# A change to a kernel

A Trainium2 kernel in raw Bass. Each change is traced through the code before it is run; then its result is given, and at the end why.

## The inputs

The reference program's inputs, by name, type and shape:

~~~text
L0_attn_x: float32 [16, 1024, 256]
L0_attn_Wq: float32 [128, 128]
L0_attn_Wk: float32 [128, 128]
L0_attn_Wv: float32 [128, 128]
L0_attn_Wo: float32 [256, 128]
L0_attn_bo: float32 [256]
L0_ffn_cn_w1: float32 [256, 256]
L0_ffn_cn_b1: float32 [256]
L0_ffn_cn_w2: float32 [256, 128]
L0_ffn_cn_b2: float32 [128]
L0_ffn_cn_w3: float32 [128, 64]
L0_ffn_cn_b3: float32 [64]
L0_ffn_cn_w4: float32 [64, 1]
L0_ffn_cn_b4: float32 [1]
L0_ffn_gc_w1: float32 [256, 128]
L0_ffn_gc_b1: float32 [128]
L0_ffn_gc_w2: float32 [128, 64]
L0_ffn_gc_b2: float32 [64]
L0_ffn_gc_w3: float32 [64, 1]
L0_ffn_gc_b3: float32 [1]
L0_ffn_adaptive_range: float32 [1]
~~~

## The kernel

This version passes the check below. Parts that the changes do not touch are left out, as marked.

~~~python
import itertools
from contextlib import ExitStack
import concourse.bass as bass
from concourse import mybir
F32 = mybir.dt.float32
BF16 = mybir.dt.bfloat16
ACT = mybir.ActivationFunctionType
ALU = mybir.AluOpType
AX = mybir.AxisListType
P = 128
BANK = 512
EPS = 1e-5
# ... lines 13 to 16 left out
NT = 8
NH = 2
TPH = 4
# ... lines 20 to 24 left out
ROWS = DH * len(TERMS)
MROWS = 3
SUM_PARTS = 2
SUM_ROWS = H * SUM_PARTS
LAID = 16 * (2 * H + NH)
LAY_AFTER = 6
LAYERS = ((1, 0, 0), (1, 0, 1), (2, 0, 0), (1, 1, 0), (3, 0, 0), (1, 1, 1), (4, 0, 0), (2, 1, 0), (3, 1, 0), (4, 1, 0))
CYCLE = len(LAYERS)
BEATS = 3 * CYCLE
# ... lines 34 to 43 left out
RING = 3
SPARE = 2
# ... lines 46 to 55 stand in the diff
GLOBAL = (0, 3, 5)
TWIST0, UPDATE0, TWIST1, UPDATE1 = 6, 7, 9, 10
SHIFT = 30
# ... lines 59 to 65 stand in the diff
    HP = H // 2
    SCALE = 1.0 / float(E // H) ** 0.5
    MU = 2 * 2 * TPH
    assert (S, E, D // H) == (1024, 256, DH)
    x_dram = a["x"].rearrange("n (p t) e -> n p t e", p=P)
    out_dram = a["out"].rearrange("n (p t) e -> n p t e", p=P)
    with ExitStack() as ctx:
        def sb(name, shape, dt=F32):
            return ctx.enter_context(nc.sbuf_tensor(name, shape, dt))
        def sem(name):
            return ctx.enter_context(nc.semaphore(name))
# ... lines 77 to 79 left out
        x_in = sb("x_in", [P, NT, E])
        x_sb = sb("x_sb", [P, NT, E])
# ... lines 82 to 85 left out
        couple = sb("couple", [P, 4, BANK])
# ... lines 87 to 92 left out
        y_sb = sb("y_sb", [P, NT, E])
        proj_sb = [sb(f"proj{h}", [P, BANK])[:, :] for h in range(2)]
        rest_sb = [sb(f"rest{h}", [P, BANK])[:, :] for h in range(2)]
        state = sb("state", [P, 2, 2, S])
# ... lines 97 to 105 left out
        b4, gb3, ar = sb("b4", [P, 1]), sb("gb3", [P, 1]), sb("ar", [P, 1])
        b4_half, gb3_half = sb("b4_half", [P, 1]), sb("gb3_half", [P, 1])
        ones = sb("ones", [P, P])
        ident = sb("ident", [P, P])
        sign = sb("sign", [P, 1])
        tenth = sb("tenth", [P, 1])
        ar_token = sb("ar_token", [P, 1])
        ar_global = sb("ar_global", [P, 1])
        shift = [sb(f"shift{k}", [P, 1]) for k in range(2)]
        warm = sb("warm", [P, 1])
        max_parts = sb("max_parts", [P, 2, 2, MU])
        max_all = sb("max_all", [P, MU])
        max_rest = sb("max_rest", [P, MU])
# ... lines 119 to 128 stand in the diff
        hg1, hg2, tg = sb("hg1", [P, 1]), sb("hg2", [D // 2, 1]), sb("tg", [P, 1])
# ... lines 130 to 135 stand in the diff
        heads_laid, sums_laid = sem("heads_laid"), [sem(f"sums_laid{h}") for h in range(NH)]
        scores_done, pv_done = sem("scores_done"), sem("pv_done")
        max_done = [sem(f"max_done{i}") for i in range(2)]
# ... lines 139 to 166 stand in the diff
            "p (j n) -> p j n", j=4)]
        ones_rows = lambda side: k_rows[64 * side + 32:64 * side + 64, :, :, :].rearrange(
            "p s h n -> p (s h n)").bitcast(F32)
        def valid(b):
            return 0 <= b < N
# ... lines 172 to 197 left out
        def bank_of(evacuated, count):
            return banks[place[evacuated.name, count]]
        def track(b):
            return (1, 0) if b == N - 1 else (0, b)
# ... lines 202 to 207 left out
        def layer_end(b, cycle, l):
# ... lines 209 to 214 stand in the diff
            def max_units(done, upto):
# ... lines 216 to 299 left out
            load(gb3[:, :], a["gb3"].partition_broadcast(P))
# ... lines 301 to 309 stand in the diff
            def ending():
                b = N - 1
                lay_heads(b, GROUPS - 1)
                e.wait_ge(norm_act[2], 4 * b)
# ... lines 314 to 331 stand in the diff
                    if valid(b) and n and n % NT == 0:
                        lay_heads(b, n // NT - 1)
                if b == N - 1:
                    ending()
                    break
                for j in range(BEATS):
# ... lines 338 to 344 left out
                    if valid(b) and j == 0:
                        if b:
                            e.wait_ge(norm_act[2], 4 * b)
                            e.wait_ge(mid_stored, 16 * b)
                        e.dma_start(x_sb[:, :, :], x_dram[b]).then_inc(x_loaded, 16)
# ... lines 350 to 355 stand in the diff
        def tensor_program(e):
# ... lines 357 to 371 left out
            def misc_bank(evacuated, count):
                return ring_bank(evacuated, count, REST)
# ... lines 374 to 440 left out
            def turn_state(b, i):
                h, f = i // 2, i % 2
                if f == 0:
                    e.wait_ge(norm_act[2], 4 * b + 2 * h + 2)
                ps = misc_bank(state_ready, 4 * b + i + 1)
                for t in range(h * TPH, (h + 1) * TPH):
# ... lines 447 to 464 stand in the diff
                    ps = misc_bank(g_act, 3 * b + 1)
                    for k in range(2):
                        m = e.matmul(ps[:, 0:1], g1[:, k, :], mean_g[:, k:k + 1], start=(k == 0), stop=(k == 1))
                    m.then_inc(g_done, 1)
                if beat == GLOBAL[1]:
                    e.wait_ge(g_act, 3 * b + 1)
                    ps = misc_bank(g_act, 3 * b + 2)
                    e.matmul(ps[0:D // 2, 0:1], g2[:, :], hg1[:, :], start=True, stop=True).then_inc(g_done, 1)
# ... lines 473 to 510 left out
            def ending():
# ... lines 512 to 514 left out
                for j in range(END_BEATS + 1):
                    for two, at in ((b - 1, j), (b, j - SHIFT)):
                        if 0 <= at < BEATS:
                            cycle, beat = divmod(at, CYCLE)
                            coupling(two, cycle, beat)
# ... lines 520 to 535 stand in the diff
            for h in range(NH):
# ... lines 537 to 545 left out
            for b in range(-1, N):
# ... lines 547 to 570 left out
                for j in range(BEATS):
# ... lines 572 to 578 left out
                    if valid(b + 2):
                        if j in TURN_X:
                            turn_x(b + 2, TURN_X.index(j))
                        if j in PROJECT_QK:
                            i = PROJECT_QK.index(j)
# ... lines 584 to 591 stand in the diff
                                project_out(b, i)
                        if j in STATE:
                            turn_state(b, STATE.index(j))
# ... lines 595 to 597 left out
        def scalar_program(e):
# ... lines 599 to 613 left out
            def normalize(i, dst, src, first, last):
                for t in range(first, last):
                    m = e.activation(dst(t), src(t), ACT.Identity, bias=offset[i][:, t:t + 1],
                                     scale=rstd[i][:, t:t + 1])
                m.then_inc(norm_act[i], 1)
# ... lines 619 to 643 left out
            def take_v(b, h):
# ... lines 645 to 647 left out
                e.activation(v_sb[:, b % 2, h * TPH:(h + 1) * TPH, :, 0:DH],
                             bank_of(v_ready, 2 * b + h + 1).rearrange("p (t h d) -> p t h d", t=TPH, h=H),
                             ACT.Copy).then_inc(v_ready, 1)
            def take_state(b, i):
                h, f = i // 2, i % 2
# ... lines 653 to 669 stand in the diff
                    e.activation(hg1[:, :], bank_of(g_act, 3 * b + 1)[:, 0:1], ACT.Gelu, bias=gb1[:, 0:1]).then_inc(g_act, 1)
                if beat == GLOBAL[1]:
                    e.wait_ge(g_done, 3 * b + 2)
                    e.activation(hg2[:, :], bank_of(g_act, 3 * b + 2)[0:D // 2, 0:1], ACT.Gelu, bias=gb2[:, 0:1]).then_inc(g_act, 1)
                if beat == GLOBAL[2]:
                    e.wait_ge(g_done, 3 * b + 3)
                    if b:
                        e.wait_ge(shift_ready, b)
# ... lines 678 to 687 left out
            def layer_out(b, cycle, l):
# ... lines 689 to 692 left out
                if layer == 1:
                    e.activation(hidden[k][:, 0, 2 * c + m, :], ps, ACT.Gelu, bias=b1[:, m:m + 1]).then_inc(hid_done[k], 1)
                if layer == 2:
                    e.activation(hidden[k][:, 1, c, :], ps, ACT.Gelu, bias=b2[:, 0:1]).then_inc(hid_done[k], 1)
                if layer == 3:
                    e.activation(hidden[k][:, 1, 2 + c, 0:HALF], ps[:, 0:HALF], ACT.Gelu,
                                 bias=b3[:, 0:1]).then_inc(hid_done[k], 1)
                if layer == 4:
                    if cycle:
# ... lines 702 to 709 stand in the diff
                        e.activation(couples[k][:, c, HALF:BANK], layer_bank(b, l, 1)[:, 0:HALF], ACT.Tanh,
                                     bias=b4_half[:, 0:1], scale=0.5).then_inc(hid_done[k], 1)
# ... lines 712 to 718 stand in the diff
                normalize(0, lambda t: x_in[:, t, 0:D], lambda t: x_in[:, t, 0:D], 2 * i, 2 * i + 2)
# ... lines 720 to 731 left out
            def ending():
                b = N - 1
                for j in range(END_BEATS + 1):
                    for two, at in ((b - 1, j), (b, j - SHIFT)):
                        if 0 <= at < BEATS:
                            cycle, beat = divmod(at, CYCLE)
                            layer_out(two, cycle, beat)
# ... lines 739 to 761 stand in the diff
                for n in range(STEPS):
# ... lines 763 to 772 left out
                for j in range(BEATS):
# ... lines 774 to 780 left out
                    if valid(b + 2):
                        for i in range(4):
                            if j == NORM0[i]:
                                if i == 0:
                                    e.wait_ge(rstd_done[0], b + 3)
# ... lines 786 to 791 left out
                        if j in SPLIT:
                            i = SPLIT.index(j)
# ... lines 794 to 807 stand in the diff
                                if i == 0:
                                    e.wait_ge(rstd_done[1], b + 1)
                                normalize(1, lambda t: y_sb[:, t, :], lambda t: y_sb[:, t, :], 2 * i, 2 * i + 2)
                            if j == NORM2[i]:
                                if i == 0:
                                    e.wait_ge(rstd_done[2], b + 1)
# ... lines 814 to 816 left out
        def vector_program(e):
# ... lines 818 to 836 left out
            def row_stats(i, src, first, last):
                for t in range(first, last):
                    m = e.bn_stats(stats[i][:, t, :], src(t))
                if last == NT:
                    m.then_inc(stats_done[i], 1)
            def row_moments(i, b):
                e.wait_ge(stats_done[i], b + 1)
                if b:
                    e.wait_ge(norm_act[i], 4 * b)
                for t in range(NT):
                    m = e.bn_aggr(moments[i][:, t, :], stats[i][:, t, :])
                m.then_inc(moments_done[i], 1)
# ... lines 849 to 862 left out
            def divide(b, h):
                half = feat_h[:, h * BANK:(h + 1) * BANK]
                e.wait_ge(sums_laid[h], 16 * SUM_PARTS * (b + 1))
                e.tensor_tensor(half, half, sums_h[:, h * BANK:(h + 1) * BANK], ALU.mult).then_inc(divided, 1)
            def twist(b, cycle, c):
                k, before = track(b)
                at = 4 * before + 2 * cycle + c
# ... lines 870 to 877 stand in the diff
                k, before = track(b)
                at = 4 * before + 2 * cycle + c
                half = state[:, b % 2, 1, c * BANK:(c + 1) * BANK]
                e.wait_ge(twist_a_done[k], at + 1)
                e.wait_ge(twist_b_done[k], at + 1)
                e.tensor_tensor(half, half, couples[k][:, 3, :], ALU.subtract).then_inc(state_b_done[k], 1)
            def mean(b):
                e.wait_ge(state_ready, 4 * (b + 1))
                e.tensor_tensor(mean_g[:, :], sums[:, :, 0], sums[:, :, 1], ALU.add).then_inc(mean_done, 1)
                e.wait_ge(mean_done, 2 * b + 1)
                e.tensor_scalar(mean_g[:, :], mean_g[:, :], 1.0 / S, None, ALU.mult).then_inc(mean_done, 1)
            def cycles(b, j, last):
                for at in range(last):
                    if j == CYCLE * at + TWIST0:
                        twist(b, at, 0)
                    if j == CYCLE * at + UPDATE0:
                        update(b, at, 0)
                    if j == CYCLE * at + TWIST1:
# ... lines 896 to 906 stand in the diff
                e.tensor_tensor(y_sb[:, rows, :], bank_of(y_taken, 4 * b + i + 1).rearrange("p (u e) -> p u e", u=2),
                                bo[:, :].unsqueeze(1).to_broadcast([P, 2, E]), ALU.add).then_inc(y_taken, 1)
            def stats_y(b, i):
                e.wait_ge(y_taken, 4 * b + i + 1)
                row_stats(1, lambda t: y_sb[:, t, :], 2 * i, 2 * i + 2)
                if i == 3:
# ... lines 913 to 920 stand in the diff
                    m = e.tensor_scalar(dst(t), src(t), rstd[i][:, t:t + 1], offset[i][:, t:t + 1], ALU.mult, ALU.add)
                return m
# ... lines 923 to 941 left out
            def ending():
                b = N - 1
                for j in range(END_BEATS + 1):
# ... lines 945 to 950 left out
                    for h in range(NH):
# ... lines 952 to 985 stand in the diff
            e.memset(max_wide[:, MROWS * MU:P], 0.0)
# ... lines 987 to 998 left out
            for b in range(-1, N):
                if b == -1:
# ... lines 1001 to 1003 left out
                    e.tensor_scalar(g3_all[:, :], ones[0:D // 2, :], g3[:, 0:1], None, ALU.mult)
                    e.tensor_scalar(b4_half[:, :], b4[:, :], 0.5, None, ALU.mult)
# ... lines 1006 to 1011 stand in the diff
                    upto = units_in_step(b, n, 2)
# ... lines 1013 to 1017 left out
                for j in range(BEATS):
                    if valid(b - 1) and j == 0:
                        mean(b - 1)
                    if valid(b + 2) and j in STATS0:
                        i = STATS0.index(j)
                        if i == 0:
                            e.wait_ge(x_in_loaded, 16 * (b + 2))
# ... lines 1025 to 1032 stand in the diff
                        for h in range(NH):
                            if j == DIVIDE[h]:
# ... lines 1035 to 1048 left out
        def gpsimd_program(e):
            taken = [0]
            def finished(instruction):
                taken[0] += 1
                instruction.then_inc(pool_step, 1)
                e.wait_ge(pool_step, taken[0])
# ... lines 1055 to 1068 left out
            def row_rstd(i, b):
                e.wait_ge(moments_done[i], b + 1)
                finished(e.tensor_scalar(rstd[i][:, :], moments[i][:, :, 1], EPS, None, ALU.add))
                finished(e.tensor_tensor(rstd[i][:, :], rstd[i][:, :], minus_half[:, :], ALU.pow))
                finished(e.tensor_scalar(offset[i][:, :], moments[i][:, :, 0], -1.0, None, ALU.mult))
                e.tensor_tensor(offset[i][:, :], offset[i][:, :], rstd[i][:, :], ALU.mult).then_inc(rstd_done[i], 1)
# ... lines 1075 to 1100 left out
            def twist(b, cycle, c):
                k, before = track(b)
                at = 4 * before + 2 * cycle + c
# ... lines 1104 to 1111 stand in the diff
                k, before = track(b)
                at = 4 * before + 2 * cycle + c
                half = state[:, b % 2, 0, c * BANK:(c + 1) * BANK]
                e.wait_ge(twist_a_done[k], at + 1)
                e.wait_ge(twist_b_done[k], at + 1)
                e.tensor_tensor(half, half, couples[k][:, 2, :], ALU.add).then_inc(state_a_done[k], 1)
            def cycles(b, j, last):
                for at in range(last):
                    if j == CYCLE * at + TWIST0:
                        twist(b, at, 0)
                    if j == CYCLE * at + UPDATE0:
                        update(b, at, 0)
                    if j == CYCLE * at + TWIST1:
                        twist(b, at, 1)
                    if j == CYCLE * at + UPDATE1:
                        update(b, at, 1)
            def make_shift(b):
                k, before = track(b)
# ... lines 1130 to 1156 stand in the diff
                    if j == GLOBAL[2]:
# ... lines 1158 to 1189 stand in the diff
                            pattern=[[-1, P]], channel_multiplier=1).then_inc(const_pool, 1)
# ... lines 1191 to 1199 left out
            for b in range(-1, N):
                for n in range(STEPS):
# ... lines 1202 to 1209 stand in the diff
                for j in range(BEATS):
# ... lines 1211 to 1218 stand in the diff
                            row_rstd(0, b + 2)
# ... lines 1220 to 1222 left out
                        if j in PROJECT_QK:
                            i = PROJECT_QK.index(j)
                            split_rest(b + 2, i // 2, i % 2)
# ... lines 1226 to 1236 stand in the diff
                        if j in ADD1:
                            add_rows(b, ADD1.index(j))
# ... lines 1239 to 1286 left out
~~~

## The check

Each version is built for the chip and then run in the instruction-level simulator with its race detector on. The run must end, and the outputs must be finite and agree with the reference within bounds. A version can fail by a data race, a semaphore race, a deadlock, NaN or inf, wrong values, a read of memory that it has not written, or a refusal by the build. The simulator fills memory that was never written with NaN and refuses most reads of bytes that still belong to an earlier tile. The race detector takes semaphore waits and drains, with what follows from them, as order. Queue order serves between TensorE's matmuls and transposes, except in the row-tile case below; on another engine it does not order a compute instruction's write after an earlier compute instruction's read, whatever the distance. It also counts as data races, when nothing orders them, two engines on one PSUM bank and 32-partition quadrant, reads included; two matmuls from different row tiles of one tiling mode into one bank and quadrant; and two Pool instructions in which different Q7 cores both read or both write the same 16 partitions, the cores being counted from each operand's start partition. A wait on an engine's compute instruction covers its earlier compute instructions. Most reads of SBUF or PSUM bytes last written under another tensor's name are refused, padding included.

## Change 1, to the kernel above

~~~diff
--- before.py
+++ after.py
@@ -46,10 +46,12 @@
 REST = 2
 LEAD = 112
 LEAD0 = 60
-LAST_BEAT, LAST_STEP = 27, 1
+RELOAD = 12
+LAY_COUPLING = (8, 11)
+FACTORS, WHOLE, CROSS, KEEP = 2, tuple(range(5, 13)), (13, 14, 15, 16), 18
+STORE, LOAD = 32, 40
 STATS0, ROOT0, NORM0, TURN_X = (0, 1, 2, 3), 3, (5, 6, 7, 8), (8, 9)
 PROJECT_QK, SPLIT, PROJECT_V = (17, 18, 23, 24), (20, 21, 26, 27), (22, 29)
-BACK, STATS3, ROOT3, NORM3, ADD_OUT = (8, 9, 10, 11), (10, 11, 12, 13), 14, (16, 17, 20, 24), 26
 INVERT, DIVIDE, WO, STATS1, ROOT1 = 2, (4, 5), (5, 5, 6, 6), (6, 6, 7, 7), 7
 NORM1, ADD1, STATS2, ROOT2 = (10, 11, 12, 13), (11, 12, 13, 15), (14, 16, 17, 18), 19
 NORM2, STATE = (21, 22, 23, 24), (26, 27, 28, 29)
@@ -59,7 +61,7 @@
 END_BEATS = SHIFT + BEATS
 END_DIVIDE, END_WO, END_Y, END_ROOT1 = (5, 6), (5, 5, 7, 7), (5, 5, 7, 7), 8
 END_NORM1, END_ROOT2, END_NORM2, END_STATE = (14, 14, 15, 16), 18, (20, 20, 21, 21), (24, 25, 26, 27)
-END_BACK, END_STATS3, END_ROOT3, END_NORM3, END_OUT = (32, 32, 34, 34), (33, 34, 34, 35), 38, (40, 41, 42, 43), 42
+END_KEEP, END_FACTORS, END_WHOLE, END_CROSS = 24, 32, 33, 35
 def attention_ffn_program(nc, a):
     N, S, E = a["x"].shape
     D = E // 2
@@ -119,10 +121,17 @@
         max_wide = sb("max_wide", [P, P], BF16)
         max_split = max_wide[:, 0:MROWS * MU].rearrange("p (s j q) -> p s j q", s=2 * 2, j=MROWS)
         max_rows = sb("max_rows", [P, 1, P], BF16)
-        stats = [sb(f"stats{i}", [P, NT, 6]) for i in range(4)]
-        moments = [sb(f"moments{i}", [P, NT, 2]) for i in range(4)]
-        rstd = [sb(f"rstd{i}", [P, NT]) for i in range(4)]
-        offset = [sb(f"offset{i}", [P, NT]) for i in range(4)]
+        stats = [sb(f"stats{i}", [P, NT, (6, 6, 12)[i]]) for i in range(3)]
+        moments = [sb(f"moments{i}", [P, NT, 2]) for i in range(3)]
+        rstd = [sb(f"rstd{i}", [P, NT]) for i in range(3)]
+        offset = [sb(f"offset{i}", [P, NT]) for i in range(3)]
+        kappa = sb("kappa", [P, 2, 3, NT])
+        kept = sb("kept", [P, 2, 4, NT])
+        parts_of_mean = sb("parts_of_mean", [P, 2, NT])
+        factor = sb("factor", [P, 6, NT])
+        scales = sb("scales", [P, 4, NT])
+        ar_third, ar_rest = sb("ar_third", [P, 1]), sb("ar_rest", [P, 1])
+        shift_token = [sb(f"shift_token{k}", [P, 1]) for k in range(2)]
         minus_half = sb("minus_half", [P, NT])
         sums = sb("sums", [P, 2, NH])
         mean_g = sb("mean_g", [P, 2])
@@ -130,6 +139,7 @@
         first_weights, weights_loaded, x_in_loaded = sem("first_weights"), sem("weights_loaded"), sem("x_in_loaded")
         first_loaded = [sem(f"first_loaded{i}") for i in range(4)]
         x_loaded, mid_stored, out_stored = sem("x_loaded"), sem("mid_stored"), sem("out_stored")
+        x_back, kappa_laid = sem("x_back"), [sem(f"kappa_laid{c}") for c in range(2)]
         rows_laid = [[sem(f"rows_laid{i}{g}") for g in range(NG)] for i in range(2)]
         pool_laid = [sem(f"pool_laid{g}") for g in range(NG)]
         max_turned, max_rows_laid = sem("max_turned"), sem("max_rows_laid")
@@ -139,28 +149,28 @@
         ffn_done = [sem(f"ffn_done{k}") for k in range(2)]
         xT_done, qk_done, v_done = sem("xT_done"), sem("qk_done"), sem("v_done")
         wo_done = sem("wo_done")
-        yT_done, fin_done, g_done = sem("yT_done"), sem("fin_done"), sem("g_done")
+        yT_done, g_done = sem("yT_done"), sem("g_done")
         exp_done, heads_evac = sem("exp_done"), sem("heads_evac")
         featx_ready, qk_evac, v_ready = sem("featx_ready"), sem("qk_evac"), sem("v_ready")
-        state_ready, fin_evac = sem("state_ready"), sem("fin_evac")
+        state_ready = sem("state_ready")
         y_taken, mid_done = sem("y_taken"), sem("mid_done")
         g_act = sem("g_act")
         hid_done, coupled = [[sem(f"{name}{k}") for k in range(2)] for name in ("hid_done", "coupled")]
-        norm_act = [sem(f"norm_act{i}") for i in range(4)]
+        norm_act = [sem(f"norm_act{i}") for i in range(3)]
         ones_laid = sem("ones_laid")
         const_dve, max_taken, max_joined = sem("const_dve"), sem("max_taken"), sem("max_joined")
         inverted, divided = sem("inverted"), sem("divided")
         mean_done = sem("mean_done")
         twist_b_done, state_b_done = [[sem(f"{name}{k}") for k in range(2)] for name in ("twist_b_done", "state_b_done")]
-        stats_done = [sem(f"stats_done{i}") for i in range(4)]
-        moments_done = [sem(f"moments_done{i}") for i in range(4)]
+        stats_done = [sem(f"stats_done{i}") for i in range(3)]
+        moments_done = [sem(f"moments_done{i}") for i in range(3)]
         const_pool, pool_step, max_cut = sem("const_pool"), sem("pool_step"), sem("max_cut")
         rest_done, low_done, added1 = sem("rest_done"), sem("low_done"), sem("added1")
-        shift_ready, last_added = sem("shift_ready"), sem("last_added")
+        shift_ready, scales_ready, out_made, moments_kept = (
+            sem("shift_ready"), sem("scales_ready"), sem("out_made"), sem("moments_kept"))
         twist_a_done, state_a_done = [[sem(f"{name}{k}") for k in range(2)] for name in ("twist_a_done", "state_a_done")]
-        end_stats, end_moments, end_rstd = sem("end_stats"), sem("end_moments"), sem("end_rstd")
-        end_norm, end_added, end_stored = sem("end_norm"), sem("end_added"), sem("end_stored")
-        rstd_done = [sem(f"rstd_done{i}") for i in range(4)]
+        end_whole, end_cross, end_added, end_stored = sem("end_whole"), sem("end_cross"), sem("end_added"), sem("end_stored")
+        rstd_done = [sem(f"rstd_done{i}") for i in range(3)]
         hidden = [p_sb, q_rows[:, N % 2, :, :].rearrange("p s n -> p (s n)").bitcast(F32).rearrange(
             "p (i j n) -> p i j n", i=2, j=4)]
         couples = [couple, k_rows[:, N % 2, 0:4, :].rearrange("p s n -> p (s n)").bitcast(F32).rearrange(
@@ -209,6 +219,14 @@
             return BEATS * b + CYCLE * cycle + l + 1
         def end_of(b, cycle, layer, c, m=0):
             return layer_end(b, cycle, LAYERS.index((layer, c, m)))
+        def by_token(tile):
+            return tile.rearrange("p (q t) -> p t q", t=TPH)
+        def other_of(b):
+            return state[:, b % 2, :, :].rearrange("p f (t e) -> p (f t) e", t=TPH)
+        QUARTER = E // 4
+        CROSSING = ((0, 2, ALU.add), (1, 3, ALU.subtract), (2, 0, ALU.subtract), (3, 1, ALU.add))
+        def quarter(tile, first, last, q):
+            return tile[:, first:last, q * QUARTER:(q + 1) * QUARTER]
         def sync_program(e):
             def load(dst, src):
                 e.dma_start(dst, src).then_inc(weights_loaded, 16)
@@ -301,9 +319,28 @@
             load(ar[:, :], a["ar"].partition_broadcast(P))
             def load_x(b):
                 e.wait_ge(xT_done, 2 * b)
-                if valid(b - 5):
-                    e.wait_ge(out_stored, 16 * (b - 4))
+                if valid(b - 4):
+                    e.wait_ge(out_stored, 16 * (b - 3))
                 e.dma_start(x_in[:, :, :], x_dram[b]).then_inc(x_in_loaded, 16)
+            def load_back(b):
+                e.wait_ge(xT_done, 2 * min(b + 4, N))
+                e.wait_ge(mid_stored, 16 * (b + 1))
+                if b:
+                    e.wait_ge(out_stored, 16 * b)
+                e.dma_start(x_in[:, :, :], out_dram[b]).then_inc(x_back, 16)
+            def lay_coupling(b, cycle, c):
+                k, before = track(b)
+                if cycle < 2:
+                    e.wait_ge(coupled[k], 4 * before + 2 * cycle + c + 1)
+                else:
+                    e.wait_ge(hid_done[k], end_of(before, cycle, 4, c))
+                if b >= 2 and cycle == 0:
+                    e.wait_ge(scales_ready, b - 1)
+                e.dma_start(kappa[:, b % 2, cycle, TPH * c:TPH * (c + 1)],
+                            couples[k][0:1, c, :]).then_inc(kappa_laid[c], 16)
+            def store_out(b):
+                e.wait_ge(out_made, b + 1)
+                e.dma_start(out_dram[b], x_in[:, :, :]).then_inc(out_stored, 16)
             load_x(1)
             for g in range(NG):
                 lay_first_rows(g)
@@ -314,18 +351,33 @@
                 e.wait_ge(mid_stored, 16 * b)
                 e.dma_start(x_sb[:, :, :], x_dram[b]).then_inc(x_loaded, 16)
                 lay_sums(b)
+                load_back(b - 1)
+                for cycle in range(3):
+                    for c in range(2):
+                        lay_coupling(b - 1, cycle, c)
+                for cycle in range(3):
+                    for c in range(2):
+                        lay_coupling(b, cycle, c)
+                    if cycle == 0:
+                        store_out(b - 1)
                 for i in range(4):
                     rows = slice(2 * i, 2 * i + 2)
-                    e.wait_ge(end_added, i + 1)
-                    e.dma_start(out_dram[b][:, rows, :], y_sb[:, rows, :]).then_inc(end_stored, 16)
+                    e.wait_ge(end_added, 4 * (i // 2) + 4)
+                    e.dma_start(out_dram[b][:, rows, :], other_of(b - 1)[:, rows, :]).then_inc(end_stored, 16)
             done = 0
             for b in range(-1, N):
-                if valid(b + 2) and b + 2 >= 2:
+                if valid(b + 2) and 2 <= b + 2 < 4:
                     load_x(b + 2)
+                if valid(b - 2):
+                    lay_coupling(b - 2, 2, 1)
                 for n in range(STEPS):
                     upto = units_in_step(b, n, 2)
                     max_units(done, upto)
                     done = max(done, upto)
+                    if valid(b - 2) and n == STORE:
+                        store_out(b - 2)
+                    if valid(b - 2) and valid(b + 2) and n == LOAD:
+                        load_x(b + 2)
                     if 0 <= b < N - 1:
                         for at in range(3 * n // 2, 3 * (n + 1) // 2):
                             lay_row(b + 1, at)
@@ -350,6 +402,13 @@
                     if valid(b) and j == ADD1[3] + 1:
                         e.wait_ge(added1, 4 * (b + 1))
                         e.dma_start(out_dram[b], x_sb[:, :, :]).then_inc(mid_stored, 16)
+                    if valid(b - 1):
+                        if j == RELOAD:
+                            load_back(b - 1)
+                        for cycle in range(3):
+                            for c in range(2):
+                                if j == CYCLE * cycle + LAY_COUPLING[c]:
+                                    lay_coupling(b - 1, cycle, c)
             e.wait_ge(mid_stored, 16 * (N - 1))
             e.wait_ge(out_stored, 16 * (N - 1))
             e.wait_ge(end_stored, 16 * 4)
@@ -447,18 +506,6 @@
                     m = e.transpose(ps[:, t % TPH * P:(t % TPH + 1) * P], y_sb[:, t, f * P:(f + 1) * P],
                                     ident[:, :])
                 m.then_inc(yT_done, 1)
-            def turn_back(b, j):
-                if j % 2 == 0 and b < N - 1:
-                    e.wait_ge(last_added, 2 * b + j // 2 + 1)
-                if j % 2 == 0 and b == N - 1:
-                    e.wait_ge(state_a_done[1], 5 + j // 2)
-                    e.wait_ge(state_b_done[1], 5 + j // 2)
-                ps = misc_bank(fin_evac, 4 * b + j + 1)
-                for u in range(2):
-                    for f in range(2):
-                        m = e.transpose(ps[:, u * E + f * P:u * E + (f + 1) * P],
-                                        state[:, b % 2, f, (2 * j + u) * P:(2 * j + u + 1) * P], ident[:, :])
-                m.then_inc(fin_done, 1)
             def global_net(b, beat):
                 if beat == GLOBAL[0]:
                     e.wait_ge(mean_done, 2 * (b + 1))
@@ -520,16 +567,10 @@
                             if cycle == 0:
                                 global_net(two, beat)
                     for i in range(4):
-                        if j == BACK[i]:
-                            turn_back(b - 2, i)
                         if j == END_WO[i]:
                             project_out(b, i)
                         if j == END_STATE[i]:
                             turn_state(b, i)
-                        if j == END_BACK[i]:
-                            turn_back(b - 1, i)
-                for i in range(4):
-                    turn_back(b, i)
             e.wait_ge(const_pool, 2)
             e.wait_ge(const_dve, 1)
             spare_banks(-2)
@@ -584,8 +625,6 @@
                             project_qk(b + 2, i // 2, i % 2)
                         if j in PROJECT_V:
                             project_v(b + 2, PROJECT_V.index(j))
-                    if valid(b - 2) and j in BACK:
-                        turn_back(b - 2, BACK.index(j))
                     if valid(b):
                         for i in range(4):
                             if j == WO[i]:
@@ -653,17 +692,12 @@
                 e.wait_ge(yT_done, 4 * b + i + 1)
                 if i == 0:
                     if b >= 2:
-                        e.wait_ge(fin_done, 4 * (b - 1))
+                        e.wait_ge(out_made, b - 1)
                     if b:
                         e.wait_ge(mean_done, 2 * b)
-                e.activation(state[:, b % 2, f, h * BANK:(h + 1) * BANK], bank_of(state_ready, 4 * b + i + 1), ACT.Copy,
+                e.activation(by_token(state[:, b % 2, f, h * BANK:(h + 1) * BANK]),
+                             bank_of(state_ready, 4 * b + i + 1).rearrange("p (t q) -> p t q", t=TPH), ACT.Copy,
                              accum_out=sums[:, f, h:h + 1]).then_inc(state_ready, 1)
-            def take_back(b, j):
-                e.wait_ge(fin_done, 4 * b + j + 1)
-                if j == 0 and 0 < b < N - 1:
-                    e.wait_ge(out_stored, 16 * b)
-                e.activation((y_sb if b == N - 1 else x_in)[:, 2 * j:2 * j + 2, :],
-                             bank_of(fin_evac, 4 * b + j + 1).rearrange("p (u e) -> p u e", u=2), ACT.Copy).then_inc(fin_evac, 1)
             def global_net(b, beat):
                 if beat == GLOBAL[0]:
                     e.wait_ge(g_done, 3 * b + 1)
@@ -702,8 +736,8 @@
                         before = 4 * batches + 2 * cycle - 1 + c
                         e.wait_ge(twist_a_done[k], before)
                         e.wait_ge(twist_b_done[k], before)
-                    elif 0 < b < N - 1:
-                        e.wait_ge(last_added, 2 * b - 1 + c)
+                    if b or cycle:
+                        e.wait_ge(kappa_laid[c], 16 * (3 * b + cycle))
                     if b == N - 1:
                         e.activation(couples[k][:, c, 0:HALF], layer_bank(b, l, 0)[:, 0:HALF], ACT.Tanh,
                                      bias=b4_half[:, 0:1], scale=0.5)
@@ -712,7 +746,7 @@
                     else:
                         e.activation(couples[k][:, c, :].rearrange("p (s n) -> p s n", s=2), coupling_banks(l), ACT.Tanh,
                                      bias=b4_half[:, 0:1], scale=0.5).then_inc(hid_done[k], 1)
-                    if cycle < 2 or b == N - 1:
+                    if cycle < 2:
                         scale_coupling(b, cycle, l)
             e.wait_ge(rstd_done[0], 1)
             for i in range(4):
@@ -739,23 +773,14 @@
                             if cycle == 0:
                                 global_net(two, beat)
                     for i in range(4):
-                        if j == BACK[i]:
-                            take_back(b - 2, i)
-                        if j == NORM3[i]:
-                            if i == 0:
-                                e.wait_ge(rstd_done[3], b - 1)
-                            normalize(3, lambda t: x_in[:, t, :], lambda t: x_in[:, t, :], 2 * i, 2 * i + 2)
                         if j == END_STATE[i]:
                             take_state(b, i)
-                        if j == END_BACK[i]:
-                            take_back(b - 1, i)
-                        if j == END_NORM3[i]:
-                            if i == 0:
-                                e.wait_ge(rstd_done[3], b)
-                            normalize(3, lambda t: x_in[:, t, :], lambda t: x_in[:, t, :], 2 * i, 2 * i + 2)
                 for h in range(NH):
-                    for i in range(2 * h, 2 * h + 2):
-                        take_back(b, i)
+                    e.wait_ge(scales_ready, N + h)
+                    for t in range(h * TPH, (h + 1) * TPH):
+                        m = e.activation(y_sb[:, t, :], x_sb[:, t, :], ACT.Identity, bias=scales[:, 3, t:t + 1],
+                                         scale=scales[:, 1, t:t + 1])
+                    m.then_inc(end_cross, 1)
             for b in range(-1, N):
                 if b == 0:
                     e.wait_ge(const_dve, 2)
@@ -794,14 +819,6 @@
                             split_mid(b + 2, i // 2, i % 2)
                         if j in PROJECT_V:
                             take_v(b + 2, PROJECT_V.index(j))
-                    if valid(b - 2):
-                        if j in BACK:
-                            take_back(b - 2, BACK.index(j))
-                        for i in range(4):
-                            if j == NORM3[i]:
-                                if i == 0:
-                                    e.wait_ge(rstd_done[3], b - 1)
-                                normalize(3, lambda t: x_in[:, t, :], lambda t: x_in[:, t, :], 2 * i, 2 * i + 2)
                     if valid(b):
                         for i in range(4):
                             if j == NORM1[i]:
@@ -870,8 +887,6 @@
                 e.wait_ge(coupled[k], at + 1)
                 if at:
                     e.wait_ge(state_b_done[k], at)
-                if 0 < b < N - 1 and (cycle, c) == (0, 0):
-                    e.wait_ge(last_added, 2 * b)
                 e.tensor_tensor(couples[k][:, 3, :], couples[k][:, c, :], state[:, b % 2, 0, c * BANK:(c + 1) * BANK],
                                 ALU.mult).then_inc(twist_b_done[k], 1)
             def update(b, cycle, c):
@@ -896,11 +911,6 @@
                         twist(b, at, 1)
                     if j == CYCLE * at + UPDATE1:
                         update(b, at, 1)
-            def stats_out(b, i):
-                e.wait_ge(fin_evac, 4 * b + i + 1)
-                row_stats(3, lambda t: x_in[:, t, :], 2 * i, 2 * i + 2)
-                if i == 3:
-                    row_moments(3, b)
             def take_y(b, i):
                 rows = slice(2 * i, 2 * i + 2)
                 e.wait_ge(wo_done, 4 * b + i + 1)
@@ -913,8 +923,13 @@
                     row_moments(1, b)
             def stats_x(b, i):
                 e.wait_ge(added1, 4 * b + i + 1)
-                row_stats(2, lambda t: x_sb[:, t, :], 2 * i, 2 * i + 2)
+                if b and i == 0:
+                    e.wait_ge(moments_kept, b)
+                for t in range(2 * i, 2 * i + 2):
+                    e.bn_stats(stats[2][:, t, 0:6], x_sb[:, t, :].rearrange("p (q e) -> p q e", q=4)[:, 0:4:3, :])
+                    m = e.bn_stats(stats[2][:, t, 6:12], x_sb[:, t, QUARTER:3 * QUARTER])
                 if i == 3:
+                    m.then_inc(stats_done[2], 1)
                     row_moments(2, b)
             def shift_and_scale(i, dst, src, first, last):
                 for t in range(first, last):
@@ -952,34 +967,23 @@
                         if j == END_DIVIDE[h]:
                             divide(b, h)
                     cycles(b - 1, j, 2)
-                    cycles(b, j - SHIFT, 3)
+                    cycles(b, j - SHIFT, 2)
                     for i in range(4):
-                        if j == STATS3[i]:
-                            stats_out(b - 2, i)
                         if j == END_Y[i]:
                             end_y(b, i)
                         if j == END_NORM1[i]:
                             end_norm1(b, i)
                         if j == END_NORM2[i]:
                             end_norm2(b, i)
-                        if j == END_STATS3[i]:
-                            stats_out(b - 1, i)
                 for h in range(NH):
-                    for i in range(2 * h, 2 * h + 2):
-                        e.wait_ge(fin_evac, 4 * b + i + 1)
-                        for t in range(2 * i, 2 * i + 2):
-                            m = e.bn_stats(stats[0][:, t, :], y_sb[:, t, :])
-                    m.then_inc(end_stats, 1)
-                    e.wait_ge(end_stats, h + 1)
-                    for t in range(h * TPH, (h + 1) * TPH):
-                        m = e.bn_aggr(moments[0][:, t, :], stats[0][:, t, :])
-                    m.then_inc(end_moments, 1)
-                for i in range(4):
-                    rows = slice(2 * i, 2 * i + 2)
-                    e.wait_ge(end_rstd, i // 2 + 1)
-                    shift_and_scale(0, lambda t: y_sb[:, t, :], lambda t: y_sb[:, t, :], 2 * i, 2 * i + 2).then_inc(end_norm, 1)
-                    e.wait_ge(end_norm, i + 1)
-                    e.tensor_tensor(y_sb[:, rows, :], y_sb[:, rows, :], x_sb[:, rows, :], ALU.add).then_inc(end_added, 1)
+                    first, last = h * TPH, (h + 1) * TPH
+                    e.wait_ge(scales_ready, N + h)
+                    if h == 0:
+                        e.wait_ge(out_made, N - 1)
+                    for t in range(first, last):
+                        m = e.tensor_scalar(other_of(b - 1)[:, t, :], x_sb[:, t, :], scales[:, 0, t:t + 1],
+                                            scales[:, 2, t:t + 1], ALU.mult, ALU.add)
+                    m.then_inc(end_whole, 1)
             e.memset(sign[0:D // 2, :], 1.0)
             e.memset(sign[D // 2:D, :], -1.0)
             e.memset(heads_ps[:, :], 0.0)
@@ -1006,6 +1010,8 @@
                     e.tensor_scalar(gb3_half[:, :], gb3[:, :], 0.5, None, ALU.mult)
                     e.tensor_scalar(tenth[:, :], sign[:, :], 0.1, None, ALU.mult)
                     e.tensor_scalar(ar_token[:, :], sign[:, :], ar[:, 0:1], 0.3, ALU.mult, ALU.mult)
+                    e.tensor_scalar(ar_third[:, :], ar[:, :], 0.3, None, ALU.mult)
+                    e.tensor_scalar(ar_rest[:, :], ar[:, :], 0.7, None, ALU.mult)
                     e.tensor_scalar(ar_global[:, :], sign[:, :], ar[:, 0:1], 0.7, ALU.mult,
                                     ALU.mult).then_inc(const_dve, 1)
                 for n in range(STEPS):
@@ -1025,8 +1031,6 @@
                         row_stats(0, lambda t: x_in[:, t, :], 2 * i, 2 * i + 2)
                         if i == 3:
                             row_moments(0, b + 2)
-                    if valid(b - 2) and j in STATS3:
-                        stats_out(b - 2, STATS3.index(j))
                     if valid(b):
                         if j == INVERT:
                             invert(b)
@@ -1104,8 +1108,6 @@
                 e.wait_ge(coupled[k], at + 1)
                 if at:
                     e.wait_ge(state_a_done[k], at)
-                if 0 < b < N - 1 and (cycle, c) == (0, 0):
-                    e.wait_ge(last_added, 2 * b)
                 e.tensor_tensor(couples[k][:, 2, :], couples[k][:, c, :], state[:, b % 2, 1, c * BANK:(c + 1) * BANK],
                                 ALU.mult).then_inc(twist_a_done[k], 1)
             def update(b, cycle, c):
@@ -1130,27 +1132,72 @@
                 e.wait_ge(g_act, 3 * (b + 1))
                 if 0 < b < N - 1:
                     e.wait_ge(coupled[0], 4 * b)
-                e.tensor_scalar(shift[k][:, :], tg[:, :], ar_global[:, 0:1], tenth[:, 0:1], ALU.mult,
-                                ALU.add).then_inc(shift_ready, 1)
-            def store_out(b):
-                e.wait_ge(norm_act[3], 4 * (b + 1))
-                e.wait_ge(mid_stored, 16 * (b + 1))
-                e.dma_start(out_dram[b], x_in[:, :, :], accum_op=ALU.add).then_inc(out_stored, 16)
-            def last_half(b, c):
-                cols = slice(c * BANK, (c + 1) * BANK)
-                real, other = state[:, b % 2, 0, cols], state[:, b % 2, 1, cols]
-                e.wait_ge(hid_done[0], end_of(b, 2, 4, c))
-                finished(e.tensor_scalar(couple[:, c, :], couple[:, c, :], ar_token[:, 0:1], shift[0][:, 0:1], ALU.mult,
+                e.tensor_scalar(shift_token[k][:, :], tg[:, :], ar_rest[:, 0:1], 0.1, ALU.mult, ALU.add)
+                finished(e.tensor_scalar(shift[k][:, :], tg[:, :], ar_global[:, 0:1], tenth[:, 0:1], ALU.mult,
                                          ALU.add))
-                if c == 0:
-                    e.wait_ge(state_a_done[0], 4 * b + 4)
-                    e.wait_ge(state_b_done[0], 4 * b + 4)
-                else:
-                    e.wait_ge(last_added, 2 * b + 1)
-                e.tensor_tensor(couple[:, 2, :], couple[:, c, :], other, ALU.mult)
-                finished(e.tensor_tensor(couple[:, 3, :], couple[:, c, :], real, ALU.mult))
-                e.tensor_tensor(real, real, couple[:, 2, :], ALU.add)
-                e.tensor_tensor(other, other, couple[:, 3, :], ALU.subtract).then_inc(last_added, 1)
+                e.sem_inc(shift_ready, 1)
+            def keep(b):
+                r, off, cross, spread = (kept[:, b % 2, i, :] for i in range(4))
+                d, d2 = parts_of_mean[:, 0, :], parts_of_mean[:, 1, :]
+                e.wait_ge(rstd_done[2], b + 1)
+                e.tensor_tensor(d, stats[2][:, :, 7], stats[2][:, :, 1], ALU.subtract)
+                e.tensor_tensor(d2, stats[2][:, :, 10], stats[2][:, :, 4], ALU.subtract)
+                e.tensor_tensor(spread, rstd[2][:, :], rstd[2][:, :], ALU.mult)
+                e.tensor_copy(off, offset[2][:, :])
+                finished(e.tensor_copy(r, rstd[2][:, :]))
+                e.tensor_tensor(spread, spread, moments[2][:, :, 1], ALU.mult)
+                finished(e.tensor_tensor(d, d, d2, ALU.add))
+                finished(e.tensor_scalar(d, d, 0.25, None, ALU.mult))
+                finished(e.tensor_tensor(cross, d, r, ALU.mult))
+                e.sem_inc(moments_kept, 1)
+            def factors(b, first, last):
+                cols = slice(first, last)
+                k1, k2, k3 = (kappa[:, b % 2, i, cols] for i in range(3))
+                r, off, cross, spread = (kept[:, b % 2, i, cols] for i in range(4))
+                f = [factor[:, i, cols] for i in range(6)]
+                whole, turned, whole_off, turned_off = (scales[:, i, cols] for i in range(4))
+                for c in range(first // TPH, last // TPH):
+                    e.wait_ge(kappa_laid[c], 16 * 3 * (b + 1))
+                e.tensor_tensor(f[0], k1, k2, ALU.mult)
+                finished(e.tensor_tensor(f[1], k1, k2, ALU.add))
+                e.tensor_scalar(k3, k3, ar_third[:, 0:1], shift_token[track(b)[0]][:, 0:1], ALU.mult, ALU.add)
+                finished(e.tensor_scalar(f[0], f[0], -1.0, 1.0, ALU.mult, ALU.add))
+                e.tensor_tensor(f[2], f[1], k3, ALU.mult)
+                finished(e.tensor_tensor(f[3], f[0], k3, ALU.mult))
+                e.tensor_tensor(f[0], f[0], f[2], ALU.subtract)
+                finished(e.tensor_tensor(f[1], f[1], f[3], ALU.add))
+                e.tensor_tensor(f[2], f[0], f[0], ALU.mult)
+                e.tensor_tensor(f[3], f[1], f[1], ALU.mult)
+                finished(e.tensor_tensor(f[4], f[1], cross, ALU.mult))
+                e.tensor_tensor(f[5], f[4], f[4], ALU.mult)
+                finished(e.tensor_tensor(f[2], f[2], f[3], ALU.add))
+                finished(e.tensor_tensor(f[2], f[2], spread, ALU.mult))
+                finished(e.tensor_tensor(f[2], f[2], f[5], ALU.subtract))
+                finished(e.tensor_scalar(f[2], f[2], 0.0, EPS, ALU.max, ALU.add))
+                finished(e.tensor_tensor(f[2], f[2], minus_half[:, cols], ALU.pow))
+                e.tensor_tensor(f[0], f[0], f[2], ALU.mult)
+                e.tensor_tensor(f[1], f[1], f[2], ALU.mult)
+                finished(e.tensor_tensor(f[4], f[4], f[2], ALU.mult))
+                e.tensor_tensor(whole, f[0], r, ALU.mult)
+                e.tensor_tensor(turned, f[1], r, ALU.mult)
+                e.tensor_tensor(turned_off, f[1], off, ALU.mult)
+                finished(e.tensor_tensor(f[3], f[0], off, ALU.mult))
+                e.tensor_scalar(whole, whole, 1.0, None, ALU.add)
+                finished(e.tensor_tensor(whole_off, f[3], f[4], ALU.subtract))
+                e.sem_inc(scales_ready, 1)
+            def whole_rows(b, t):
+                if t == 0:
+                    e.wait_ge(x_back, 16 * (b + 1))
+                finished(e.tensor_scalar(other_of(b)[:, t, :], x_in[:, t, :], scales[:, 1, t:t + 1], scales[:, 3, t:t + 1],
+                                         ALU.mult, ALU.add))
+                finished(e.tensor_scalar(x_in[:, t, :], x_in[:, t, :], scales[:, 0, t:t + 1], scales[:, 2, t:t + 1],
+                                         ALU.mult, ALU.add))
+            def cross_rows(b, i):
+                to, come, op = CROSSING[i]
+                m = e.tensor_tensor(quarter(x_in, 0, NT, to), quarter(x_in, 0, NT, to), quarter(other_of(b), 0, NT, come), op)
+                finished(m)
+                if i == 3:
+                    e.sem_inc(out_made, 1)
             def ending():
                 b = N - 1
                 for j in range(END_BEATS + 1):
@@ -1158,32 +1205,30 @@
                         make_shift(b - 1)
                     if j == GLOBAL[2] + SHIFT:
                         make_shift(b)
-                    if j == LAST_BEAT:
-                        last_half(b - 1, 0)
-                    if j == BEATS:
-                        last_half(b - 1, 1)
                     cycles(b - 1, j, 2)
-                    cycles(b, j - SHIFT, 3)
-                    if j == ROOT3:
-                        row_rstd(3, b - 2)
-                    if j == ADD_OUT:
-                        store_out(b - 2)
+                    cycles(b, j - SHIFT, 2)
                     if j == END_ROOT1:
                         row_rstd(1, b)
                     if j == END_ROOT2:
                         row_rstd(2, b)
-                    if j == END_ROOT3:
-                        row_rstd(3, b - 1)
-                    if j == END_OUT:
-                        store_out(b - 1)
+                    if j == END_KEEP:
+                        keep(b)
+                    if j == END_FACTORS:
+                        factors(b - 1, 0, NT)
+                    if j == END_WHOLE:
+                        for t in range(NT):
+                            whole_rows(b - 1, t)
+                    if j == END_CROSS:
+                        for i in range(4):
+                            cross_rows(b - 1, i)
                 for h in range(NH):
-                    half = slice(h * TPH, (h + 1) * TPH)
-                    e.wait_ge(end_moments, h + 1)
-                    finished(e.tensor_scalar(rstd[0][:, half], moments[0][:, half, 1], EPS, None, ALU.add))
-                    finished(e.tensor_tensor(rstd[0][:, half], rstd[0][:, half], minus_half[:, half], ALU.pow))
-                    finished(e.tensor_scalar(offset[0][:, half], moments[0][:, half, 0], -1.0, None, ALU.mult))
-                    e.tensor_tensor(offset[0][:, half], offset[0][:, half], rstd[0][:, half],
-                                    ALU.mult).then_inc(end_rstd, 1)
+                    first, last = h * TPH, (h + 1) * TPH
+                    factors(b, first, last)
+                    e.wait_ge(end_whole, h + 1)
+                    e.wait_ge(end_cross, h + 1)
+                    for to, come, op in CROSSING:
+                        rows = quarter(other_of(b - 1), first, last, to)
+                        e.tensor_tensor(rows, rows, quarter(y_sb, first, last, come), op).then_inc(end_added, 1)
             e.memset(ident[:, :], 0.0).then_inc(const_pool, 1)
             e.wait_ge(const_pool, 1)
             e.affine_select(out=ident[:, :], in_=ident[:, :], compare_op=ALU.not_equal, fill=1.0, base=0,
@@ -1202,8 +1247,15 @@
                     upto = units_in_step(b, n, 2)
                     max_units(done, upto)
                     done = max(done, upto)
-                    if valid(b - 2) and n == LAST_STEP:
-                        last_half(b - 2, 1)
+                    if valid(b - 2):
+                        if n == FACTORS:
+                            factors(b - 2, 0, NT)
+                        if n in WHOLE:
+                            whole_rows(b - 2, WHOLE.index(n))
+                        if n in CROSS:
+                            cross_rows(b - 2, CROSS.index(n))
+                    if valid(b - 1) and n == KEEP:
+                        keep(b - 1)
                 if b == N - 1:
                     ending()
                     break
@@ -1211,8 +1263,6 @@
                     if valid(b - 1):
                         if j == GLOBAL[2]:
                             make_shift(b - 1)
-                        if j == LAST_BEAT:
-                            last_half(b - 1, 0)
                         cycles(b - 1, j, 2)
                     if valid(b + 2):
                         if j == ROOT0:
@@ -1226,11 +1276,6 @@
                         if j in SPLIT:
                             i = SPLIT.index(j)
                             split_low(b + 2, i // 2, i % 2)
-                    if valid(b - 2):
-                        if j == ROOT3:
-                            row_rstd(3, b - 2)
-                        if j == ADD_OUT:
-                            store_out(b - 2)
                     if valid(b):
                         if j == ROOT1:
                             row_rstd(1, b)
~~~

### Trace

1. Hunks in order.
- Constants: LAST_BEAT, BACK, STATS3, ROOT3, NORM3 and ADD_OUT go; RELOAD=12, LAY_COUPLING=(8,11), FACTORS=2, WHOLE=5..12, CROSS=13..16, KEEP=18, STORE=32, LOAD=40 and the END_ ones come.
- Tiles: stats[2] is 12 wide; index 3 of stats, moments, rstd and offset goes; kappa, kept, parts_of_mean, factor, scales, ar_third, ar_rest, shift_token come.
- Semaphores: fin_*, last_added, end_stats and others go; x_back, kappa_laid, scales_ready, out_made, moments_kept, end_whole, end_cross come.
- Sync: load_back, lay_coupling, store_out, a later load_x.
- Tensor: turn_back goes. Scalar: token-order state write, take_back and norm 3 go, kappa_laid wait.
- Vector: stats_x splits quarters, stats_out goes, new ending. Pool: keep, factors, whole_rows, cross_rows replace last_half and store_out.

2. Is the algebra equal? Sign is +1 on partitions 0-63 and -1 on 64-127. An update gives q0+k·q2, q2-k·q0, q1-k·q3, q3+k·q1, which is exactly CROSSING. With z=q0+i·q2 each cycle multiplies by 1-ik. Three give f0=(1-k1k2)-(k1+k2)k3 and f1=(k1+k2)+(1-k1k2)k3, as `factors` writes them. The mean is f1·(S12-S03)/256. The bn_stats means at columns 7, 10, 1, 4 times 0.25, times r, give it. The variance is (f0²+f1²)·spread-(f1·cross)². The scales are 1+f0·r, f1·r, f0·off-f4, f1·off, used in that order. The values hold.

3. k3: cycle 2 is now left as raw tanh, also for N-1 (`if cycle < 2`). Old: couple·ar_token+shift. New at partition 0: ·0.3ar + (tg·0.7ar+0.1). Sign there is +1, so equal. tg per partition comes from g3_all, g3 spread over all columns.

4. Token order: `"p (q t) -> p t q"` puts token q of tile t at column 4q+t. Row 0 of couples, 512 values, lands in `kappa[:, b % 2, cycle, TPH*c:...]` as partition q, column t. The counts are 128·4=512. other_of: f stride 1024, t stride 256, merging to eight rows of 256. Both fit.

5. Kappa reuse. lay(b,0) waits `scales_ready, b - 1`, which is factors(b-2) done. For b=2 that is 1, from factors(0). Cycles 1 and 2 follow on the same issuer after that wait. Can two DMAs share kappa_laid[c] in flight? The next lay needs the next tanh, and that tanh waits `16 * (3 * b + cycle)`. For N-1 on couples[1] the tanh of cycle 0 waits 48(N-1), every earlier one landed. No mixed count arises.

6. Beats of the lays: tanh at 6, 9, 16, 19, 26, 29; lays at 8, 11, 18, 21, 28 and 31. BEATS is 30, so 31 never fires. `if valid(b - 2): lay_coupling(b - 2, 2, 1)` at the head of the next trip supplies it, and in the last trip ending() lays all six for N-2. Six per batch, three per c, agrees with factors' 48(b+1).

7. x_in by hand. Trip 1: load_x(3) at the top, turned at beats 8 and 9, then load_back(0) at beat 12 waits xT_done 8 and mid_stored 16. Trip 2: whole_rows(0) after x_back 16, cross_rows, out_made 1, store_out(0) at n=32, load_x(4) at n=40 waiting out_stored 16 and xT_done 8. Then load_back(1) waits xT_done 10 and out_stored 16. Last trip: store_out(N-3) at n=32, load_back(N-2) in ending waits 2N, 16(N-1), 16(N-2). Each writer waits for the prior reader. STEPS is set in left-out lines; whether it exceeds 40 is not shown.

8. Same bytes in DRAM: load_back reads out_dram[b] after its mid_stored, and store_out follows out_made, which follows x_back. Ordered; the full semaphore increment marks landing, as the Trainium skill's "DMA: Bandwidth & Descriptors" states.

9. State as scratch. whole_rows(b) overwrites state[b%2] in trip b+2. Remaining users: cycle 2's layer 1 matmuls, Pool's f=0 update, Vector's f=1 update, twists. Is Vector's last update covered? The Tensor waits on it stand in left-out lines. Likely they put state_b_done into that chain.

10. Pool hazards. In factors every dependent pair is parted by a finished(): f0,f1 | k3,f0 | f2,f3 | f0,f1 | f2,f3,f4 | f5,f2 and so on; f5 and the final `whole` add precede a waited instruction. keep: d and d2 wait at r's copy, spread's second product at d's. `sem_inc` follows a wait on pool_step, so it is a true completion signal although the sequencer performs it.

11. keep against writers: stats[2] is rewritten only after `moments_kept, b`; moments[2] later on the same engine; rstd[2] and offset[2] by Pool after the finished waits. kept[b%2] was last read by factors(b-2) a trip before. In the ending ROOT2 at 18 precedes KEEP at 24. shift_token[0]: factors(b) runs at n=2 of trip b+2, before make_shift(b+1) in its beats. N-1 uses slot 1.

12. Deadlock in the ending? Sync: load_back, six lays for N-2, two for N-1 cycle 0 (scalar beats 36, 39), store_out(N-2), then the rest. Pool's factors at 32 need lays of beat 29; cross at 35 comes behind x_back and behind make_shift's wait for g_act at 3N, which Scalar's beat 35 gives. Scalar at 46 needs cycle 0 laid, at 56 cycle 1, issued after out_made N-1 from Pool's 35. No cycle forms.

13. Final half loops. scales_ready reaches N-1 before, then N and N+1, matching `N + h`. Vector overwrites other_of(N-2) after `out_made, N - 1`. Its store_out source is x_in, not state. Scalar overwrites y_sb; its transposes ended, since take_state waited yT_done. Pool waits end_whole and end_cross; each half gives four end_added, and the stores wait 4, 4, 8, 8. Second-half factors touch columns 4-7 only.

14. Operands: bn_stats takes a [P,2,64] view with quarters 0 and 3; the Trainium skill does not say how the builder treats that rank. Elements total 128, output six wide. Pool touches no PSUM. ar_third and ar_rest precede ar_global's const_dve increment. Growth in SBUF is under 1 KiB; semaphores fall by three.

15. Removed waits: last_added guarded couple reuse and state; kappa_laid now guards couples[c], and state_a_done/state_b_done guard columns 2 and 3, no longer used by last_half. Fin banks leave the ring on both sides together.

16. Weighing: no fault was found. The riskiest new access is whole_rows writing state[b%2] as scratch, closed by `e.wait_ge(kappa_laid[c], 16 * 3 * (b + 1))` ahead of it. Residual doubt lies in the three-dimensional bn_stats input and unseen Tensor waits. The forecast is that the check should be met.

Verdict before the run: it passes the check (chance of passing: 80 in 100).

### Result

The version passed the check. It also gave the right result on a Trainium2 chip.

## Why change 1 passed

A near version failed with a data race:

~~~text
RaceCondition: Single-core race (core 0)
READ(x_sb) without proper synchronization with prior op WRITE(x_sb) which is DVE instruction #5436, but this READ is only synchronized with DVE instructions through #5435.
Prior Instruction I-46075 : DVE TensorScalarPtr wait:S[scales_ready]>=16 out=[dt.float32@x_sb_set:[[2048, 128], [1, 256]]] in=[dt.float32@x_sb_set:[[2048, 128], [1, 256]], dt.float32@scales_set:[[32, 128], [1, 1]], dt.float32@scales_set+16:[[32, 128], [1, 1]]] op0=AluOpType.mult reverse0=False op1=AluOpType.add reverse1=False apply_transpose=False is_tensor_scalar_addr=False is_scalar_tensor_tensor=False is_tensor_tensor_scan=False negate_second_output=False 
[cut]
~~~

From that version to this one:

~~~diff
--- before.py
+++ after.py
@@ -364,5 +364,5 @@
                     rows = slice(2 * i, 2 * i + 2)
                     e.wait_ge(end_added, 4 * (i // 2) + 4)
-                    e.dma_start(out_dram[b][:, rows, :], x_sb[:, rows, :]).then_inc(end_stored, 16)
+                    e.dma_start(out_dram[b][:, rows, :], other_of(b - 1)[:, rows, :]).then_inc(end_stored, 16)
             done = 0
             for b in range(-1, N):
@@ -979,7 +979,9 @@
                     first, last = h * TPH, (h + 1) * TPH
                     e.wait_ge(scales_ready, N + h)
+                    if h == 0:
+                        e.wait_ge(out_made, N - 1)
                     for t in range(first, last):
-                        m = e.tensor_scalar(x_sb[:, t, :], x_sb[:, t, :], scales[:, 0, t:t + 1], scales[:, 2, t:t + 1],
-                                            ALU.mult, ALU.add)
+                        m = e.tensor_scalar(other_of(b - 1)[:, t, :], x_sb[:, t, :], scales[:, 0, t:t + 1],
+                                            scales[:, 2, t:t + 1], ALU.mult, ALU.add)
                     m.then_inc(end_whole, 1)
             e.memset(sign[0:D // 2, :], 1.0)
@@ -1226,6 +1228,6 @@
                     e.wait_ge(end_cross, h + 1)
                     for to, come, op in CROSSING:
-                        e.tensor_tensor(quarter(x_sb, first, last, to), quarter(x_sb, first, last, to),
-                                        quarter(y_sb, first, last, come), op).then_inc(end_added, 1)
+                        rows = quarter(other_of(b - 1), first, last, to)
+                        e.tensor_tensor(rows, rows, quarter(y_sb, first, last, come), op).then_inc(end_added, 1)
             e.memset(ident[:, :], 0.0).then_inc(const_pool, 1)
             e.wait_ge(const_pool, 1)
~~~

The riskiest place is the closing loop over `for h in range(NH)`. Scalar computes `e.activation(y_sb[:, t, :], x_sb[:, t, :], ACT.Identity, ...)` and Vector computes the other product from the same rows. Both start on `e.wait_ge(scales_ready, N + h)`, and neither waits for the other before its own half.

In the near version Vector wrote `x_sb[:, t, :]` in place. The message gives the earlier access as that TensorScalarPtr write of `x_sb`, waiting `S[scales_ready]>=16`. Its scalars at offsets 0 and 16 of `scales` fit t = 0, hence h = 0 and N = 16. The reader's line is cut; likely it is Scalar's activation on the same rows, because Pool's crossing waits for `end_whole`.

Here Vector writes `other_of(b - 1)[:, t, :]`, so both engines only read `x_sb`. The new destination is scratch of batch N-2, last read by Pool's `cross_rows(b - 1, i)`. `e.wait_ge(out_made, N - 1)` orders the overwrite after it, since `out_made` reaches N-1 with batch N-2. Pool then waits `end_whole` and `end_cross`, and the stores read `other_of(b - 1)` after `end_added`.

The rule comes from the message and the code: a write and a read of the same bytes on two engines need a wait between them. The architecture page calls such unsynchronised access a real hazard; the near version on the chip is not run.

The trace in hindsight. The forecast was right. Step 13 decided the ending: it closed the new destination with "after `out_made, N - 1`" and counted the stores' waits as 4, 4, 8, 8, which recount correctly. It never asked whether Scalar and Vector meet on `x_sb`, the place where the near version raced; only the out-of-place write makes that safe. Step 9 leaned on Tensor waits in left-out lines, and step 7 on an unprinted STEPS. The pass settles, for the check, step 14's doubt about the bn_stats input of rank three, and the chip run gave the right result.

To carry over. Where two engines start from one semaphore and share an input tile, check that neither writes its result over that input; if the result moves to a reused buffer, find the wait that covers that buffer's last reader.
